# A change to a kernel

A Trainium2 kernel in Tile. Each change is traced through the code before it is run; then its result is given, and at the end why.

## The inputs

The reference program's inputs, by name, type and shape:

~~~text
x: float32 [16, 128, 128]
ctx_1024: float32 [16, 128, 128]
g_xattn: float32 [4]
g_ffn: float32 [4]
L0_xattn_W_proj: float32 [128, 128]
L0_xattn_b_proj: float32 [128]
L0_ffn_Wg: float32 [128, 8]
L0_ffn_W1: float32 [8, 128, 256]
L0_ffn_W2: float32 [8, 128, 256]
L0_ffn_W3: float32 [8, 256, 128]
L1_xattn_gamma_x: float32 [128]
L1_xattn_beta_x: float32 [128]
L1_xattn_gamma_l: float32 [128]
L1_xattn_beta_l: float32 [128]
L1_xattn_Wq: float32 [128, 512]
L1_xattn_Wkv: float32 [128, 1024]
L1_xattn_Wo: float32 [512, 128]
L1_ffn_router_w: float32 [16, 128]
L1_ffn_router_bias: float32 [16]
L1_ffn_up_proj: float32 [16, 128, 64]
L1_ffn_gate_proj: float32 [16, 128, 64]
L1_ffn_down_proj: float32 [16, 64, 128]
L1_ffn_sh_gate: float32 [128, 128]
L1_ffn_sh_up: float32 [128, 128]
L1_ffn_sh_down: float32 [128, 128]
L2_xattn_W_q: float32 [128, 128]
L2_xattn_b_q: float32 [128]
L2_xattn_W_k: float32 [128, 128]
L2_xattn_b_k: float32 [128]
L2_xattn_W_v: float32 [128, 128]
L2_xattn_b_v: float32 [128]
L2_xattn_W_out: float32 [128, 128]
L2_xattn_b_out: float32 [128]
L2_ffn_W_r: float32 [128, 128]
L2_ffn_W_k: float32 [128, 128]
L2_ffn_W_v: float32 [128, 128]
L2_ffn_mu_r: float32 [128]
L2_ffn_mu_k: float32 [128]
L3_xattn_Wq: float32 [128, 128]
L3_xattn_bq: float32 [128]
L3_xattn_Wk: float32 [128, 128]
L3_xattn_bk: float32 [128]
L3_xattn_Wv: float32 [128, 128]
L3_xattn_bv: float32 [128]
L3_xattn_Wo: float32 [128, 128]
L3_xattn_bo: float32 [128]
L3_ffn_Wr: float32 [8, 128]
L3_ffn_W1: float32 [8, 512, 128]
L3_ffn_b1: float32 [8, 512]
L3_ffn_W2: float32 [8, 128, 512]
L3_ffn_b2: float32 [8, 128]
~~~

## The kernel

This version passes the check below. Parts that the changes do not touch are left out, as marked.

~~~python
from contextlib import ExitStack
from functools import partial
from heapq import heappop, heappush
from itertools import count
import numpy as np
import concourse.bass as bass
import concourse.tile as tile
from concourse import mybir
from concourse.masks import make_identity
from concourse._compat import with_exitstack
F32 = mybir.dt.float32
FR = mybir.dt.float32r
BF = mybir.dt.bfloat16
# ... lines 14 to 16 left out
AX = mybir.AxisListType
PSUM = bass.MemoryType.PSUM
DRAM = bass.MemoryType.DRAM
P = 128
B = 16
G = 4
NG = B // G
N = G * P
EPS = 1e-5
BIG = 1e30
SHIFT = 27.375
def _layout(*parts):
    at, out = 0, {}
    for name, n in parts:
        out[name] = (at, n)
# ... lines 32 to 45 stand in the diff
    ("wproj", P), ("wg", 8), ("wo1", 512), ("router", 16), ("wout2", P),
    ("w_r", P), ("w_k", P), ("w_v", P), ("wo3", P), ("wr3", 8),
)
SPLIT = {
    2: _layout(("wq1", 512), ("wk1", 512), ("wkrot1", 512), ("wv1", 512)),
    3: _layout(("gate", 1024), ("up", 1024), ("down", 1024),
               ("sh_gate", P), ("sh_up", P), ("sh_down", P)),
    4: _layout(("wq2", P), ("wk2", P), ("wq3", P), ("wk3", P), ("wv2", P), ("wv3", P)),
}
@with_exitstack
def flamingo_kernel(ctx: ExitStack, tc: tile.TileContext, x_in, ctx_in, const, cols, rows, mats,
                    split2, split3, split4, ffn0, ffn3, fixed, out):
    nc = tc.nc
    keep = ctx.enter_context(tc.tile_pool(name="keep", bufs=1))
    small = ctx.enter_context(tc.tile_pool(name="small", bufs=2))
    grp = ctx.enter_context(tc.tile_pool(name="grp", bufs=2))
    psum = ctx.enter_context(tc.tile_pool(name="psum", bufs=6, space=PSUM))
    dram = ctx.enter_context(tc.tile_pool(name="dram", bufs=1, space=DRAM))
    def s_tile(name, dtype=F32):
        return psum.tile([P, N], dtype, tag="s", name=name)
    def y_tile(name):
        return psum.tile([P, N], F32, tag="y", name=name, bufs=1)
    def c_tile(name, dtype=F32):
        return psum.tile([P, N], dtype, tag="c", name=name, bufs=1)
    def flat(ap):
        return ap.rearrange("p a b -> p (a b)")
    def by(ap, n):
        return ap.rearrange("p (a b) -> p a b", a=n)
    def over(ap, axis, n):
        shape = list(ap.shape)
        shape.insert(axis, n)
        return ap.unsqueeze(axis).to_broadcast(shape)
    def mm3(dst, lhsT, rhs, start=True, stop=True):
        nc.tensor.matmul(dst, lhsT=lhsT[0], rhs=rhs[0], start=start, stop=False)
        nc.tensor.matmul(dst, lhsT=lhsT[1], rhs=rhs[0], start=False, stop=False)
        nc.tensor.matmul(dst, lhsT=lhsT[0], rhs=rhs[1], start=False, stop=stop)
    def part(pair, *at):
        return tuple(t[at] for t in pair)
    def cols_of(pair, at, n):
        return part(pair, slice(None), slice(at, at + n))
# ... lines 86 to 88 left out
    def split_sb(pair, src, copy, rest):
        copy(pair[0], src)
        rest.tensor_sub(pair[1], src, pair[0].bitcast(F32))
        return pair
    def split_ps(pair, src):
        nc.scalar.copy(pair[0], src)
# ... lines 95 to 97 left out
    for g in range(NG):
        x_t.append(keep.tile([P, G, P], F32, tag=f"x{g}", name=f"x{g}"))
    rows_sb = keep.tile([P, N_ROWS], F32, tag="rows", name="rows_sb")
    cols_sb = keep.tile([P, N_COLS], F32, tag="cols", name="cols_sb")
    const_sb = keep.tile([P, N_CONST], F32, tag="const", name="const_sb")
    mats_sb = keep.tile([P, N_MATS], F32, tag="mats", name="mats_sb")
# ... lines 104 to 109 left out
    def const_of(name):
        at, n = CONST[name]
        return const_sb[:, at : at + n]
    def col(name, i=0):
        at = COLS[name][0] + i
        return cols_sb[:, at : at + 1]
    def row(name):
        at, n = ROWS[name]
        return rows_sb[:, at : at + n]
    def mat(name, at=0, n=None):
        first, full = MATS[name]
        return mats_sb[:, first + at : first + at + (full if n is None else n)]
    def loads(pool, src, n, name):
        pair = pair_of(pool, name, name, (P, n))
        def piece(at):
            w = min(n - at, N)
            raw = grp.tile([P, N], F32, tag="raw", name=f"raw_{name}_{at}")[:, :w]
            nc.sync.dma_start(raw, src[:, at : at + w])
            split_sb(cols_of(pair, at, w), raw, nc.scalar.copy, nc.gpsimd)
        return pair, [partial(piece, at) for at in range(0, n, N)]
    def loads_experts(pool, src, name):
        got = [loads(pool, src[e], src.shape[2], f"{name}{e}") for e in range(8)]
        return [p for p, _ in got], [x for _, work in got for x in work]
    def named(layer, pair):
        layout = SPLIT[layer][0]
        def get(name, at=0, n=None):
            first, full = layout[name]
            return cols_of(pair, first + at, full if n is None else n)
        return get
    class Signal:
        def __init__(self):
            self.given, self.flows = False, []
        def give(self):
            self.given = True
            for flow in self.flows:
                spawn(flow)
# ... lines 146 to 149 left out
    def spawn(flow, delay=0.0):
        heappush(queue, (clock["now"] + delay, next(order), flow))
    def run():
        while queue:
            clock["now"], _, flow = heappop(queue)
            got = next(flow, None)
            if isinstance(got, Signal):
                if got.given:
                    spawn(flow)
                else:
                    got.flows.append(flow)
            elif got is not None:
                busy, delay = got
                if busy:
                    clock["free"] = max(clock["now"], clock["free"]) + busy
                    delay += clock["free"] - clock["now"]
                spawn(flow, delay)
    def steps(pieces, busy, delay=0.0):
        for piece in pieces:
            piece()
            yield busy, delay
    def in_turn(pairs, lag):
        got, out = {}, []
# ... lines 173 to 188 left out
    ident = keep.tile([P, P], F32, tag="ident", name="ident")
    make_identity(nc, ident)
    power = keep.tile([P, G], F32, tag="power", name="power")
    nc.gpsimd.memset(power, -0.5)
    ident_b = keep.tile([P, P], BF, tag="identb", name="ident_b")
    nc.vector.tensor_copy(ident_b, ident)
    ones = keep.tile([P, P], F32, tag="ones", name="ones")
    nc.gpsimd.memset(ones, 1.0)
    window = keep.tile([P, P], BF, tag="window", name="window")
    window32 = grp.tile([P, G, P], F32, tag="z", name="window32", bufs=3)[:, 0, :]
    nc.gpsimd.memset(window32, 0.0)
    for sign in (1, -1):
        nc.gpsimd.affine_select(
            out=window32, in_=window32, compare_op=ALU.is_ge, fill=-BIG, base=64,
# ... lines 203 to 208 stand in the diff
        i = layer // 2 + (4 if layer % 2 else 0)
        return gates[:, i : i + 1]
    half_gate5 = keep.tile([P, 1], F32, tag="gate5", name="gate5")
    nc.vector.tensor_scalar(half_gate5, gate(5), 0.5, None, ALU.mult)
    gated = {}
    for layer, name in ((0, "b_proj"), (4, "b_out2"), (6, "b_o3")):
        gated[layer] = keep.tile([P, P], F32, tag=f"gb{layer}", name=f"gb{layer}")
        nc.vector.tensor_scalar(gated[layer], row(name), gate(layer), None, ALU.mult)
    one_mu = keep.tile([P, 2], F32, tag="one_mu", name="one_mu")
    at = COLS["mu_r"][0]
    nc.vector.tensor_scalar(one_mu, cols_sb[:, at : at + 2], -1.0, 1.0, ALU.mult, ALU.add)
# ... lines 220 to 226 left out
    def layernorm(src, name, by_half=False):
        stats = small.tile([P, G, 6], F32, tag="stats", name=f"stats_{name}", bufs=4)
        mv = small.tile([P, G, 2], F32, tag="mv", name=f"mv_{name}", bufs=4)
# ... lines 230 to 233 left out
        rstd = small.tile([P, G], F32, tag="rstd", name=f"rstd_{name}", bufs=4)
        nc.vector.tensor_scalar(rstd, mv[:, :, 1], EPS, None, ALU.add)
# ... lines 236 to 238 left out
        for b in range(G):
# ... lines 240 to 242 left out
            nc.vector.tensor_scalar(
                dst, at, mv[:, b, 0:1], rstd[:, b : b + 1], ALU.subtract, ALU.mult)
        yield 0, 1.5
        return z
    def transposed(src, name, tile_of=c_tile):
        pt = tile_of(f"pt_{name}")
# ... lines 249 to 254 left out
    def normed_parts(pool, g, name, keep_full, bufs=None):
        pt = yield from normed_T(g, name)
        full = None
        if keep_full:
            full = pool.tile([P, N], F32, tag="zT", name=f"zT_{name}", bufs=1)
            nc.scalar.copy(full, pt)
        parts = split_ps(pair_of(pool, "z", f"z_{name}", bufs=bufs), pt)
        yield 0.5, 2.0
        return parts, full
    def add_bias(layer, g):
        nc.gpsimd.tensor_add(x_t[g], x_t[g], over(gated[layer], 1, G))
    def residual(layer, dst, src):
        nc.vector.scalar_tensor_tensor(dst, src, gate(layer), dst, ALU.mult, ALU.add)
    Q_PARTS = ((0, 3, 0, 1), (3, 2, 0, 1), (5, 1, 0, 1))
    K_PARTS = ((0, 3, 0, 0), (3, 2, 1, 0), (5, 1, 2, 0))
    def three_parts(rest, src, dst, sub):
        nc.scalar.copy(dst(0), src)
# ... lines 272 to 274 left out
    def to_parts(pool, src, name):
# ... lines 276 to 278 left out
        store = dram.tile([3, P, N], BF, tag=f"parts_{name}", name=f"partsd_{name}")
        nc.sync.dma_start(store.rearrange("a p t -> p a t"), parts)
        return store
    def to_strips(store, strips, products):
        for half in range(2):
            for i, n, first, step in products:
                src_ap = bass.AP(
                    tensor=store.tensor,
                    offset=store.offset + first * P * N + half * 64 * N,
                    ap=[[step * P * N, n], [8 * N, 8], [1, 8 * N]])
                at = 64 * half + 8 * i
                nc.sync.dma_start(flat(strips[at : at + 8 * n]), src_ap)
    def heads(ap):
        return ap.rearrange("p b (h d) -> p b h d", d=8)
    kept = {}
    def store_values(pool, layer, g, src):
        name = f"{layer}_{g}"
# ... lines 296 to 300 left out
        store = kept["v", layer, g] = dram.tile(
            [P, G, 16, 25], BF, tag=f"v_{name}", name=f"vd{name}")
        nc.sync.dma_start(store, v)
    def store_tile(pool, name, shape, src_of):
        t = pool.tile(shape, F32, tag="out", name=f"out_{name}", bufs=1)
        src_of(t)
        store = dram.tile(shape, F32, tag=f"out_{name}", name=f"outd_{name}")
        nc.sync.dma_start(store, t)
        return store
    def context_sides(pool, g):
        got = {}
        def layer0():
# ... lines 313 to 317 left out
            pt = transposed(cp, f"c0_{g}")
            kept["k", 0, g] = to_parts(pool, pt, f"k0_{g}")
            got["c"] = split_ps(pair_of(pool, "cT", f"cT_{g}", bufs=1), pt)
            store_values(pool, 0, g, c)
        def keys(name, to, bias):
# ... lines 323 to 344 stand in the diff
            self.strips, self.v, self.mx, self.y, self.po = [], {}, {}, {}, {}
            for i in range(2):
                qs = pool.tile([P, 8, N], BF, tag=f"qs{i}", name=f"qs{layer}_{i}", bufs=1)
                ks = pool.tile([P, 8, N], BF, tag=f"ks{i}", name=f"ks{layer}_{i}", bufs=1)
                for r in range(2):
                    nc.sync.dma_start(qs[64 * r + 51 : 64 * r + 52], fixed[0:1])
                    nc.sync.dma_start(ks[64 * r + 48 : 64 * r + 52], fixed[1:5])
                self.strips.append((qs, ks))
        def load(self, g):
            qs, ks = self.strips[g % 2]
            to_strips(kept.pop(("k", self.layer, g)), ks, K_PARTS)
            to_strips(kept.pop(("q", self.layer, g)), qs, Q_PARTS)
            self.v[g] = self.pool.tile([P, G, 16, 25], BF, tag="v", name=f"v{self.layer}_{g}")
            nc.sync.dma_start(self.v[g], kept.pop(("v", self.layer, g)))
        def products(self, g, b, i, r, rows, queries_first, name):
            s = s_tile(f"{name}_{self.layer}_{g}_{b}_{i}_{r}")
            windowed = self.layer == 0
            if windowed:
                nc.tensor.matmul(by(s, 4), lhsT=ident_b, rhs=over(window, 1, 4),
                                 start=True, stop=False)
            at = slice(64 * r, 64 * r + rows)
            a, c = self.strips[g % 2] if queries_first else self.strips[g % 2][::-1]
            for j in range(4):
                tok = (at, 4 * i + j, slice(b * P, b * P + P))
# ... lines 369 to 371 left out
        def maxima(self, g):
            name = f"{self.layer}_{g}"
            def one(b, i, r):
# ... lines 375 to 377 left out
                nc.vector.tensor_reduce(
                    self.mx[g][:, r, 4 * i : 4 * i + 4, b], by(s, 4), AX.X, ALU.max)
            def store():
# ... lines 381 to 383 left out
                nc.vector.tensor_scalar(m3[:, :, 0, :], mx, -1.0, None, ALU.mult)
                nc.vector.scalar_tensor_tensor(
                    rest, mx, -1.0, m3[:, :, 0, :], ALU.mult, ALU.subtract)
                nc.vector.tensor_copy(m3[:, :, 1, :], rest)
                nc.vector.tensor_sub(m3[:, :, 2, :], rest, m3[:, :, 1, :])
                pt = c_tile(f"ptm_{name}", BF)
# ... lines 390 to 393 left out
                nc.vector.tensor_copy(mT, by(pt[:96, : 2 * P], 2))
                kept = dram.tile([2, 96, P], BF, tag=f"m_{name}", name=f"md_{name}")
                nc.sync.dma_start(kept.rearrange("r a q -> a r q"), mT)
                for r in range(2):
                    nc.sync.dma_start(
                        self.strips[g % 2][0][64 * r + 48 : 64 * r + 51],
                        kept[r].rearrange("(a h b) q -> a h (b q)", a=3, b=G))
            return [partial(one, b, i, r)
                    for b in range(G) for i in range(2) for r in range(2)] + [store]
        def attend(self, g, pool_share=1):
            def first(b, i, r):
                name = f"{self.layer}_{g}_{b}_{i}_{r}"
                s = self.products(g, b, i, r, 52, False, "sT")
                p = self.pool.tile([P, N], F32, tag="p", name=f"p_{name}", bufs=3)
                nc.scalar.activation(p, s, AF.Exp, scale=8 ** -0.5)
                ph = self.pool.tile([P, N], F16, tag="ph", name=f"ph_{name}", bufs=4)
                nc.scalar.activation(ph, s, AF.Exp, scale=8 ** -0.5)
# ... lines 411 to 413 left out
            def second(b, i, r, parts):
                name = f"{self.layer}_{g}_{b}"
                if (i, r) == (0, 0):
                    self.po[g, b] = s_tile(f"po_{name}")
                po = self.po[g, b][:, : 16 * 25].rearrange("p (h d) -> p h d", d=25)
# ... lines 419 to 437 left out
        def finish(self, g):
# ... lines 439 to 443 left out
            po = c_tile(f"po2_{name}")
# ... lines 445 to 477 left out
    def top2(l, n_experts, given_probs, rev, name):
        shape = [P, G, n_experts]
        w = small.tile([P, 16, G], F32, tag="w", name=f"w_{name}")
        picked, best = [], []
        for i in range(2):
            m = small.tile([P, G], F32, tag=f"m{i}", name=f"m_{name}_{i}")
            nc.vector.tensor_reduce(m, l, AX.X, ALU.max)
            eq = small.tile(shape, F32, tag=f"eq{i}", name=f"eq_{name}_{i}")
            nc.vector.tensor_tensor(eq, l, over(m, 2, n_experts), ALU.is_ge)
            nc.vector.tensor_mul(eq, eq, over(rev, 1, G))
            rm = small.tile([P, G], F32, tag="rm", name=f"rm_{name}_{i}")
            nc.vector.tensor_reduce(rm, eq, AX.X, ALU.max)
            one = small.tile(shape, F32, tag=f"one{i}", name=f"one_{name}_{i}")
# ... lines 491 to 497 left out
        den = small.tile([P, G], F32, tag="den", name=f"den_{name}")
# ... lines 499 to 516 left out
    def router(zT, weights, n_experts, name):
        po = by(c_tile(f"lg_{name}")[:, : G * n_experts], G)
# ... lines 519 to 558 left out
    class Layer1:
        def __init__(self, pool, w):
            self.pool, self.w, self.got = pool, w, {}
# ... lines 562 to 569 left out
        def experts(self, g):
            z_stored, pw = [], {}
            def weights(e):
                if e < 8:
                    pw[e] = self.pool.tile([P, N], F32, tag="pw", name=f"pw1_{g}_{e}", bufs=3)
                    nc.sync.dma_start(pw[e], z_stored[1][e : e + 1].to_broadcast([P, N]))
            def up(e, c):
                if (e, c) == (0, 0):
                    z_stored[:] = self.got.pop(g)
                    self.got[g] = y_tile(f"py1_{g}")
                    weights(0)
                    weights(1)
                parts = glu(self.pool, z_stored[0], cols_of(self.w[e], c * P, P),
                            cols_of(self.w[e], 256 + c * P, P), pw[e], f"1_{g}_{e}_{c}")
                if c:
                    weights(e + 2)
                return parts
            def down(e, c, h):
                mm3(self.got[g], cols_of(self.w[e], 512 + c * P, P), h,
                    start=(e == 0 and c == 0), stop=(e == 7 and c == 1))
            return in_turn([(partial(up, e, c), partial(down, e, c))
                            for e in range(8) for c in range(2)], 2)
        def finish(self, g):
            return from_channels(self.pool, 1, g, self.got.pop(g))
    class Layer2:
        def __init__(self, pool, w):
            self.pool, self.w, self.got = pool, w, {}
            self.pool2 = None
            self.begun, self.projected = signals(), signals()
# ... lines 599 to 617 left out
        def values(self, g, c):
            def one(b):
                if b == 0:
                    self.got[g, c // 2, "v"] = self.pool.tile(
                        [P, G, 2, 4, 65], F32, tag="v", name=f"v2_{g}_{c}", bufs=2)
                    nc.gpsimd.memset(self.got[g, c // 2, "v"][:, :, :, :, 64:65], 1.0)
                s = s_tile(f"v_{g}_{c}_{b}")
                for i, kind in enumerate("xl"):
                    mm3(s[:, i * 256 : i * 256 + 256],
                        cols_of(self.got[g, kind], b * P, P), self.w("wv1", c * P, 256))
                nc.scalar.copy(self.got[g, c // 2, "v"][:, b, :, :, 0:64],
                               s.rearrange("p (i h d) -> p i h d", i=2, d=64))
            return [partial(one, b) for b in range(G)]
# ... lines 631 to 646 left out
                nc.vector.tensor_mul(kf, by(s, G), over(const_of("cos"), 1, G))
# ... lines 648 to 650 left out
                nc.vector.tensor_mul(rot, by(s, G), over(const_of("sin"), 1, G))
# ... lines 652 to 654 left out
        def attend(self, g, c):
            pool, scale = self.pool, 64 ** -0.5
            def scores(b2, r):
# ... lines 658 to 678 left out
            def weigh(b2, r, pT):
                name = f"2_{g}_{c}_{b2}_{r}"
                if (c % 2, b2, r) == (0, 0, 0):
                    self.got[g, c // 2, "y"] = self.pool2.tile([P, G, 4, 64], F32, tag="yv", name=f"y2_{g}_{c}",
                                                 bufs=1)
                h = 2 * (c % 2) + r
                po = by(s_tile(f"po_{name}")[:, : 2 * 65], 2)
                for j in range(2):
                    for kb in range(2):
                        nc.tensor.matmul(
                            po[:, j, :], lhsT=pT[:, (2 * j + kb) * P : (2 * j + kb) * P + P],
                            rhs=self.got[g, c // 2, "v"][:, 2 * b2 + j, kb, h, :],
                            start=(kb == 0), stop=(kb == 1))
                rec = small.tile([P, 2], F32, tag="rec2", name=f"rec_{name}", bufs=3)
                nc.vector.reciprocal(rec, po[:, :, 64])
                nc.vector.tensor_mul(self.got[g, c // 2, "y"][:, 2 * b2 : 2 * b2 + 2, h, :],
                                     po[:, :, 0:64], over(rec, 2, 64))
            units = [(b2, r) for b2 in range(2) for r in range(2)]
            return units, scores, turn, weigh
        def attended(self, g):
            got, seq = {}, []
            for c in range(4):
                units, scores, turn, weigh = self.attend(g, c)
# ... lines 702 to 710 left out
        def out(self, g, half):
            def one(b2):
# ... lines 713 to 722 left out
                po = by(s_tile(f"po2_{name}")[:, : 2 * P], 2)
                for j in range(2):
                    for i in range(2):
                        nc.tensor.matmul(
                            po[:, j, :], lhsT=yT[:, (2 * j + i) * P : (2 * j + i) * P + P],
                            rhs=mat("wo1", (2 * half + i) * P, P), start=(i == 0), stop=(i == 1))
                residual(2, x_t[g][:, 2 * b2 : 2 * b2 + 2, :], po)
            return [partial(one, b2) for b2 in range(2)]
    class Layer3:
        def __init__(self, pool, w):
            self.pool, self.w, self.got = pool, w, {}
        def begin(self, g):
            z, zT = yield from normed_parts(self.pool, g, f"3_{g}", True)
            l = small.tile([P, G, 16], F32, tag="l16", name=f"l3_{g}")
            nc.vector.tensor_add(
                l, router(zT, mat("router"), 16, f"3_{g}"), over(row("router_bias"), 1, G))
            w = top2(l, 16, False, const_of("rev16"), f"3_{g}")
# ... lines 740 to 742 left out
        def experts(self, g):
            pool, w = self.pool, self.w
            got, pw = [], {}
            def weights(e):
                if e < 8:
                    pw[e] = pool.tile([P, N], F32, tag="pw", name=f"pw3_{g}_{e}", bufs=3)
                    for i in range(2):
                        nc.sync.dma_start(
                            pw[e][64 * i : 64 * i + 64],
                            got[1][2 * e + i : 2 * e + i + 1].to_broadcast([64, N]))
            def up(e):
                if e < 0:
                    got[:] = self.got.pop(g)
                    self.got[g] = y_tile(f"py3_{g}")
                    weights(0)
                    weights(1)
                    return glu(pool, got[0], w("sh_gate"), w("sh_up"), None, f"3_{g}_s")
                parts = glu(pool, got[0], w("gate", e * P, P), w("up", e * P, P), pw.pop(e),
                            f"3_{g}_{e}")
                weights(e + 2)
                return parts
            def down(e, h):
                mm3(self.got[g], w("sh_down") if e < 0 else w("down", e * P, P), h,
                    start=(e < 0), stop=(e == 7))
            return in_turn([(partial(up, e), partial(down, e)) for e in range(-1, 8)], 2)
        def finish(self, g):
            return from_channels(self.pool, 3, g, self.got.pop(g))
    class Layer4(Attend16):
        def __init__(self, pool, w, w_out):
            super().__init__(pool, 4, w_out)
            self.w = w
        def queries(self, g):
            pool = self.pool
            z, _ = yield from normed_parts(pool, g, f"4_{g}", False, 1)
            add_bias(4, g)
            s = c_tile(f"q4_{g}")
            mm3(s, self.w("wq2"), z)
            q = pool.tile([P, N], F32, tag="kq", name=f"q4s_{g}", bufs=1)
            nc.scalar.activation(q, s, AF.Identity, bias=col("b_q2"))
            yield 0.7, 1.0
            kept["q", 4, g] = to_parts(pool, q, f"q4_{g}")
            yield 0, 2.5
    class Layer5:
        def __init__(self, pool):
            self.pool, self.got = pool, {}
        def mix(self, g):
# ... lines 789 to 791 left out
            nc.scalar.copy(flat(zT), pt)
            mixed = []
            for i, name in enumerate(("mu_r", "mu_k")):
                m = pool.tile([P, G, P], F32, tag=f"mix{i}", name=f"mix_{g}_{i}")
                nc.gpsimd.memset(m[:, :, 0:1], 0.0)
                nc.vector.tensor_scalar(
                    m[:, :, 1:P], zT[:, :, 0 : P - 1], one_mu[:, i : i + 1], None, ALU.mult)
# ... lines 799 to 818 stand in the diff
            nc.vector.scalar_tensor_tensor(r, r, 1.0, by(pv, G), ALU.add, ALU.mult)
# ... lines 820 to 911 stand in the diff
        def __init__(self, pool, w):
            self.pool, self.w, self.got, self.acc = pool, w, {}, {}
        def begin(self, g):
            z, zT = yield from normed_parts(self.pool, g, f"7_{g}", True)
            po = router(zT, mat("wr3"), 8, f"7_{g}")
            m = small.tile([P, G], F32, tag="m7", name=f"m7_{g}")
            nc.vector.tensor_reduce(m, po, AX.X, ALU.max)
            l = small.tile([P, G, 8], F32, tag="l", name=f"l7_{g}")
            nc.vector.tensor_sub(l, po, over(m, 2, 8))
            nc.scalar.activation(l, l, AF.Exp)
            den = small.tile([P, G], F32, tag="d7", name=f"d7_{g}")
            nc.vector.tensor_reduce(den, l, AX.X, ALU.add)
            nc.vector.reciprocal(den, den)
            nc.vector.tensor_mul(l, l, over(den, 2, 8))
            w = top2(l, 8, True, const_of("rev8"), f"7_{g}")
# ... lines 927 to 929 left out
        def experts(self, g):
            pool, got = self.pool, {}
            def up(e, c):
                if (e, c) == (0, 0):
                    got["z"], got["stored"] = self.got.pop(g)
                    self.acc[g] = pool.tile([P, G, P], F32, tag="acc", name=f"acc7_{g}")
                name = f"7_{g}_{e}_{c}"
                s = s_tile(f"h7_{name}")
                mm3(s, cols_of(self.w[e], c * P, P), got["z"])
                h = pool.tile([P, N], F32, tag="h", name=f"h_{name}", bufs=4)
                nc.scalar.activation(h, s, AF.Gelu, bias=col("b1", 4 * e + c))
                return split_sb(
                    pair_of(pool, "h", f"hs_{name}", bufs=5), h,
                    nc.scalar.copy if c % 2 else nc.vector.tensor_copy,
                    nc.gpsimd if c % 2 else nc.vector)
            def down(e, c, h):
                if c == 0:
                    pw = got["pw"] = pool.tile([P, N], F32, tag="pw", name=f"pw7_{g}_{e}", bufs=2)
                    nc.sync.dma_start(pw, got["stored"][e : e + 1].to_broadcast([P, N]))
                    got["py"] = (s_tile if e % 2 else y_tile)(f"py7_{g}_{e}")
                mm3(got["py"], cols_of(self.w[e], 512 + c * P, P), h, start=(c == 0), stop=(c == 3))
                if c < 3:
                    return
                acc = flat(self.acc[g])
                y = acc if e == 0 else pool.tile([P, N], F32, tag="yw", name=f"yw_{g}_{e}")
                nc.vector.scalar_tensor_tensor(
                    y, got["py"], col("b2", e), got["pw"], ALU.add, ALU.mult)
                if e:
                    nc.gpsimd.tensor_add(acc, acc, y)
            return in_turn([(partial(up, e, c), partial(down, e, c))
                            for e in range(8) for c in range(4)], 3)
        def finish(self, g):
            residual(7, x_t[g], by(transposed(self.acc.pop(g), f"y7_{g}"), G))
            nc.sync.dma_start(tokens_of(out, g), x_t[g])
# ... lines 964 to 973 stand in the diff
        signal.give()
    w4pool = open_pool("w4", 1)
    w1pool = open_pool("w1", 1)
    f = open_pool("f1")
    a = open_pool("a0", side="right")
    w4, work4 = loads(w4pool, split4, SPLIT[4][1], "w4_")
    w4 = named(4, w4)
    def first_part():
        nonlocal f, a
        l0 = Layer0(a, 0, mat("wproj"))
        prepared, fin0, routed1, fin1 = (signals() for _ in range(4))
# ... lines 985 to 987 left out
        def prepare():
            for g in range(NG):
# ... lines 990 to 995 left out
                if g == 1:
                    yield from steps(work4, 0, 1.5)
                    for side in (0, 1):
                        yield from steps(sides[side][1:], 2.0, 6.0)
                if g > 1:
                    yield from steps(sides[g][1:], 2.0, 6.0)
# ... lines 1002 to 1007 stand in the diff
        l0.flows(prepared, after0, 0.44)
        spawn(steps(work1, 0, 1.6), 16.0)
        spawn(experts(l1, routed1, fin1, 2.0))
        yield fin0[3]
        a.release()
        w2pool = open_pool("w2", 1, side="right")
        a = open_pool("a2", side="right")
        w2, work2 = loads(w2pool, split2, SPLIT[2][1], "w2_")
        spawn(steps(work2, 0, 2.0))
        l2 = Layer2(a, named(2, w2))
        yield fin1[0]
        yield 0, 10.0
        spawn(l2.begin(0))
        yield l2.begun[0]
        yield from steps(l2.values(0, 0) + l2.project(0, 0), 1.5)
        yield fin1[3]
        f.release()
        w1pool.release()
        yield from second_part(l2, w2pool)
    def second_part(l2, w2pool):
        nonlocal f, a
        w3pool = open_pool("w3", 1)
        f = open_pool("f3")
        b2 = l2.pool2 = open_pool("b2", side="right")
        w3, work3 = loads(w3pool, split3, SPLIT[3][1], "w3_")
        spawn(steps(work3, 0, 6.0))
# ... lines 1034 to 1042 stand in the diff
                spawn(l2.begin(g + 1), 10.0)
            units = l2.attended(g)
            for i in range(len(units)):
                units[i]()
                yield 1.9, 0
                if i in (1, 5, 9):
                    yield from steps(l2.project(g, i // 4 + 1), 0.9)
                if i == 9:
                    l2.projected[g].give()
                if 5 <= i < 9:
                    l2.values(g, 2)[i - 5]()
# ... lines 1054 to 1057 left out
                if more and i == 14:
                    yield l2.begun[g + 1]
                    later = l2.project(g + 1, 0) + l2.values(g + 1, 0)
                if more and i >= 14:
                    yield from steps(later[: 2], 1.2)
                    later = later[2:]
            yield from steps(l2.out(g, 1), 1.3)
# ... lines 1065 to 1070 stand in the diff
        yield from third_part(w3pool, fin3)
    def third_part(w3pool, fin3):
# ... lines 1073 to 1078 stand in the diff
            for g in range(NG):
                yield fin3[g]
                yield from l4.queries(g)
# ... lines 1082 to 1091 stand in the diff
        l4.flows(prepared, after4, 0.22)
        yield fin3[3]
# ... lines 1094 to 1117 stand in the diff
            pool.release()
    spawn(first_part())
    run()
def _constants():
    p = np.arange(P)
    half = 32
    inv = (1.0 / np.float32(10000.0) ** (np.arange(0, 64, 2, dtype=np.float32) / np.float32(64)))
    theta = np.arange(P, dtype=np.float32)[None, :] * inv.astype(np.float32)[:, None]
    angles = np.tile(theta, (4, 1))
    sign = np.where(p % 64 < half, -1.0, 1.0)[:, None]
    parts = {
# ... lines 1129 to 1134 stand in the diff
    return np.concatenate([parts[n].astype(np.float32) for n in CONST], axis=1)
def _fixed():
    rows = np.ones((5, 8, N), np.float32)
    rows[0] = SHIFT
    return rows.astype(mybir.dt.np(BF))
def _packed(inputs):
    a = {k: np.asarray(v) for k, v in inputs.items()}
    cat = np.concatenate
    def by_rows(w):
        return w.reshape(-1, P, w.shape[1]).transpose(1, 0, 2).reshape(P, -1)
    def by_half(w):
        return w.reshape(8, 2, 8, -1).transpose(1, 2, 0, 3).reshape(P, -1)
    wk = a["L1_xattn_Wkv"][:, :512]
    rot = wk.reshape(P, 8, 2, 32)[:, :, ::-1].reshape(P, 512)
    cols = {
        "gamma_x": a["L1_xattn_gamma_x"], "beta_x": a["L1_xattn_beta_x"],
# ... lines 1151 to 1162 stand in the diff
        "wproj": a["L0_xattn_W_proj"].T, "wg": a["L0_ffn_Wg"],
        "wq1": a["L1_xattn_Wq"], "wk1": wk, "wkrot1": rot, "wv1": a["L1_xattn_Wkv"][:, 512:],
        "wo1": by_rows(a["L1_xattn_Wo"]),
        "router": a["L1_ffn_router_w"].T,
        "up": a["L1_ffn_up_proj"].transpose(1, 0, 2).reshape(P, 1024),
# ... lines 1168 to 1172 left out
        "wv2": by_half(a["L2_xattn_W_v"].T),
        "wout2": a["L2_xattn_W_out"].T,
        "w_r": a["L2_ffn_W_r"].T, "w_k": a["L2_ffn_W_k"].T, "w_v": a["L2_ffn_W_v"].T,
        "wq3": a["L3_xattn_Wq"], "wk3": by_half(a["L3_xattn_Wk"]), "wv3": by_half(a["L3_xattn_Wv"]),
        "wo3": a["L3_xattn_Wo"], "wr3": a["L3_ffn_Wr"].T,
# ... lines 1178 to 1193 left out
    for i, (layout, _) in SPLIT.items():
        out[f"split{i}"] = cat([mats[n] for n in layout], axis=1)
    return {**out, "ffn0": ffn0, "ffn3": ffn3, "fixed": _fixed()}
def kernel(**inputs):
# ... lines 1198 to 1201 left out
    for name, a in _packed(inputs).items():
        a = np.ascontiguousarray(a)
# ... lines 1204 to 1206 left out
    args.append(nc.dram_tensor("out_0_dram", (B, P, P), F32, kind="ExternalOutput").ap())
# ... lines 1208 to 1211 left out
~~~

## The check

Each version is built for the chip and then run in the instruction-level simulator with its race detector on. The run must end, and the outputs must be finite and agree with the reference within bounds. A version can fail by a data race, a semaphore race, a deadlock, NaN or inf, wrong values, a read of memory that it has not written, or a refusal by the build. The simulator fills memory that was never written with NaN and refuses most reads of bytes that still belong to an earlier tile. Tile gives a tile its slot at its first write; tiles of one tag take their slots in the order in which the code first writes them, while other ready work may be reordered; a deadlock over slots is found when the kernel is built. The race detector takes semaphore waits and drains, with what follows from them, as order. Queue order serves between TensorE's matmuls and transposes, except in the row-tile case below; on another engine it does not order a compute instruction's write after an earlier compute instruction's read, whatever the distance. It also counts as data races, when nothing orders them, two engines on one PSUM bank and 32-partition quadrant, reads included; two matmuls from different row tiles of one tiling mode into one bank and quadrant; and two Pool instructions in which different Q7 cores both read or both write the same 16 partitions, the cores being counted from each operand's start partition. A wait on an engine's compute instruction covers its earlier compute instructions. Most reads of SBUF or PSUM bytes last written under another tensor's name are refused, padding included.

## Change 1, to the kernel above

~~~diff
--- before.py
+++ after.py
@@ -32,14 +32,14 @@
         at += n
     return out, at
 CONST, N_CONST = _layout(
-    ("rev8", 8), ("rev16", 16), ("revlag", P), ("cos", P), ("sin", P),
+    ("rev8", 8), ("rev16", 16), ("revlag", P), ("left", 8), ("cos", P), ("sin", P),
 )
 COLS, N_COLS = _layout(
     ("gamma_x", 1), ("beta_x", 1), ("gamma_l", 1), ("beta_l", 1), ("b_q2", 1), ("b_k2", 1),
-    ("mu_r", 1), ("mu_k", 1), ("b_q3", 1), ("b_k3", 1), ("b1", 32), ("b2", 8),
+    ("mu_r", 1), ("mu_k", 1), ("b_q3", 1), ("b_k3", 1), ("b_v3", 1), ("b1", 32), ("b2", 8),
 )
 ROWS, N_ROWS = _layout(
-    ("g_xattn", 4), ("g_ffn", 4), ("b_proj", P), ("b_out2", P), ("b_v2", P), ("b_v3", P),
+    ("g_xattn", 4), ("g_ffn", 4), ("b_proj", P), ("b_out2", P), ("b_v2", P),
     ("b_o3", P), ("router_bias", 16),
 )
 MATS, N_MATS = _layout(
@@ -203,6 +203,15 @@
             pattern=[[-sign, P]], channel_multiplier=sign,
         )
     nc.vector.tensor_copy(window, window32)
+    backwards = keep.tile([P, P], F32, tag="backwards", name="backwards")
+    nc.gpsimd.memset(backwards, 0.0)
+    nc.gpsimd.affine_select(
+        out=backwards, in_=backwards, compare_op=ALU.not_equal, fill=1.0, base=1 - P,
+        pattern=[[1, P]], channel_multiplier=1,
+    )
+    batch = keep.tile([P, 2 * B - 1], F32, tag="batch", name="batch")
+    nc.gpsimd.memset(batch, 0.0)
+    nc.gpsimd.memset(batch[:, B - 1 : B], 1.0)
     gates = keep.tile([P, 8], F32, tag="gates", name="gates")
     nc.scalar.activation(gates, rows_sb[:, 0:8], AF.Tanh)
     def gate(layer):
@@ -323,22 +332,34 @@
             s = s_tile(f"{to}_{g}")
             mm3(s, w4(name), got["c"])
             return lambda t: nc.scalar.activation(t, s, AF.Identity, bias=col(bias))
-        def values(name, to, bias):
-            s = s_tile(f"{to}_{g}")
+        def values4(t):
+            s = s_tile(f"v4_{g}")
             for b in range(G):
-                mm3(s[:, b * P : b * P + P], cols_of(got["c"], b * P, P), w4(name))
-            return lambda t: nc.vector.tensor_add(t, by(s, G), over(row(bias), 1, G))
+                mm3(s[:, b * P : b * P + P], cols_of(got["c"], b * P, P), w4("wv2"))
+            nc.vector.tensor_add(t, by(s, G), over(row("b_v2"), 1, G))
         def layer4():
             k = pool.tile([P, N], F32, tag="kq", name=f"k4s_{g}", bufs=1)
             keys("wk2", "k4", "b_k2")(k)
             kept["k", 4, g] = to_parts(pool, k, f"k4_{g}")
             v = pool.tile([P, G, P], F32, tag="kq", name=f"v4s_{g}", bufs=1)
-            values("wv2", "v4", "b_v2")(v)
+            values4(v)
             store_values(pool, 4, g, v)
         def layer6():
             kept["k", 6, g] = store_tile(pool, f"k6_{g}", [P, N], keys("wk3", "k6", "b_k3"))
-            kept["v", 6, g] = store_tile(pool, f"v6_{g}", [P, G, P], values("wv3", "v6", "b_v3"))
-        return [layer0, layer4, layer6]
+        def values6():
+            vT = pool.tile([P, N], F32, tag="kq", name=f"v6T_{g}", bufs=1)
+            keys("wv3", "v6", "b_v3")(vT)
+            po = s_tile(f"vo6_{g}")
+            for b in range(G):
+                at = slice(b * P, b * P + P)
+                nc.tensor.matmul(po[:, at], lhsT=vT[:, at], rhs=mat("wo3"), start=True, stop=True)
+            v = pool.tile([P, N], F32, tag="kq", name=f"vo6s_{g}", bufs=1)
+            nc.scalar.copy(v, po)
+            pb = s_tile(f"vb6_{g}")
+            nc.tensor.matmul(pb, lhsT=backwards, rhs=v, start=True, stop=True)
+            kept["v", 6, g] = store_tile(
+                pool, f"v6_{g}", [P, N], lambda t: nc.vector.tensor_copy(t, pb))
+        return [layer0, layer4, layer6, values6]
     class Attend16:
         def __init__(self, pool, layer, w_out):
             self.pool, self.layer, self.w_out = pool, layer, w_out
@@ -799,20 +820,20 @@
                 nc.vector.scalar_tensor_tensor(m, zT, col(name), m, ALU.mult, ALU.add)
                 mixed.append(m)
             yield 0.5, 4.0
-            pk = c_tile(f"k5_{g}")
+            pk = s_tile(f"k5_{g}")
             nc.tensor.matmul(pk, lhsT=mat("w_k"), rhs=flat(mixed[1]), start=True, stop=True)
             k = pool.tile([P, N], F32, tag="k", name=f"k5s_{g}")
             nc.scalar.activation(k, pk, AF.Relu)
-            nc.gpsimd.tensor_mul(k, k, k)
+            nc.vector.tensor_mul(k, k, pk)
             yield 0.9, 0
-            pr = c_tile(f"r5_{g}")
+            pr = s_tile(f"r5_{g}")
             for b in range(G):
                 nc.tensor.matmul(pr[:, b * P : b * P + P], lhsT=mixed[0][:, b, :],
                                  rhs=mat("w_r"), start=True, stop=True)
             r = pool.tile([P, G, P], F32, tag="r", name=f"r5s_{g}")
             nc.scalar.activation(flat(r), pr, AF.Tanh, scale=0.5)
             yield 0.9, 1.0
-            pv = c_tile(f"v5_{g}")
+            pv = s_tile(f"v5_{g}")
             for b in range(G):
                 at = slice(b * P, b * P + P)
                 nc.tensor.matmul(pv[:, at], lhsT=k[:, at], rhs=mat("w_v"), start=True, stop=True)
@@ -820,92 +841,89 @@
             nc.vector.scalar_tensor_tensor(x_t[g], r, half_gate5, x_t[g], ALU.mult, ALU.add)
             yield 0.9, 1.5
     class Layer6:
-        def __init__(self, pool, pool2, w):
-            self.pool, self.pool2, self.w, self.got = pool, pool2, w, {}
+        def __init__(self, pool, w):
+            self.pool, self.w = pool, w
             self.scores = dram.tile([B, P, 2 * P], F32, tag="scores", name="scores")
-            self.lags = dram.tile([B, P, P], F32, tag="lags", name="lags")
-            self.mean = pool.tile([P, B, P], F32, tag="mean", name="mean")
-            self.shut = pool.tile([P, P], F32, tag="shut", name="shut")
-        @staticmethod
-        def skewed(t, g, pitch, per_batch):
-            return bass.AP(tensor=t.tensor, offset=t.offset + g * G * per_batch,
-                           ap=[[pitch, P], [per_batch, G], [1, P]])
+            self.lags = dram.tile([B, 2 * P], F32, tag="lags", name="lags")
+            self.sums = y_tile("sums6")[:B, :P]
         def score(self, g):
-            pool2 = self.pool2
-            kT = pool2.tile([P, N], F32, tag="kT", name=f"kT6_{g}")
+            pool = self.pool
+            kT = pool.tile([P, N], F32, tag="kT", name=f"kT6_{g}")
             nc.sync.dma_start(kT, kept.pop(("k", 6, g)))
-            z, _ = yield from normed_parts(pool2, g, f"6_{g}", False)
+            z, _ = yield from normed_parts(pool, g, f"6_{g}", False)
             add_bias(6, g)
-            s = c_tile(f"q6_{g}")
+            s = s_tile(f"q6_{g}")
             mm3(s, self.w("wq3"), z)
-            qT = pool2.tile([P, N], F32, tag="qT", name=f"qT6_{g}")
+            qT = pool.tile([P, N], F32, tag="qT", name=f"qT6_{g}")
             nc.scalar.activation(qT, s, AF.Identity, bias=col("b_q3"))
             yield 0.7, 1.0
-            ps = c_tile(f"s6_{g}")
+            ps = s_tile(f"s6_{g}")
             for b in range(G):
                 at = slice(b * P, b * P + P)
                 nc.tensor.matmul(ps[:, at], lhsT=qT[:, at], rhs=kT[:, at], start=True, stop=True)
-            s = pool2.tile([P, G, P], F32, tag="mix0", name=f"s6s_{g}")
+            s = pool.tile([P, G, P], F32, tag="qT", name=f"s6s_{g}")
             nc.vector.tensor_copy(s, by(ps, G))
             for r in range(2):
                 nc.sync.dma_start(
                     self.scores[g * G : (g + 1) * G, :, r * P : r * P + P].rearrange(
                         "b i t -> i b t"), s)
-            d = pool2.tile([P, G, P], F32, tag="mix1", name=f"d6_{g}")
-            nc.sync.dma_start(d, self.skewed(self.scores, g, 2 * P + 1, 2 * P * P))
-            yield 0.9, 7.0
-            pm = c_tile(f"m6_{g}")
-            nc.tensor.matmul(pm, lhsT=ones, rhs=flat(d), start=True, stop=True)
-            nc.scalar.mul(flat(self.mean[:, g * G : (g + 1) * G, :]), pm, 1.0 / P)
+            d = pool.tile([P, G, P], F32, tag="kT", name=f"d6_{g}")
+            nc.sync.dma_start(d, bass.AP(
+                tensor=self.scores.tensor, offset=self.scores.offset + g * G * 2 * P * P,
+                ap=[[2 * P + 1, P], [2 * P * P, G], [1, P]]))
+            yield 0.9, 8.0
+            for b in range(G):
+                i = g * G + b
+                nc.tensor.matmul(self.sums, lhsT=batch[:, B - 1 - i : 2 * B - 1 - i],
+                                 rhs=d[:, b, :], start=(i == 0), stop=(i == B - 1))
             yield 0.9, 1.0
         def choose(self):
             pool = self.pool
-            left = pool.tile([P, P], F32, tag="left", name="left")
-            nc.vector.tensor_reduce(left, self.mean.rearrange("p b u -> p u b"), AX.X, ALU.add)
-            for i in range(5):
-                m = small.tile([P, 1], F32, tag="tm", name=f"tm_{i}")
-                nc.vector.tensor_reduce(m, left, AX.X, ALU.max)
-                eq = pool.tile([P, P], F32, tag="teq", name=f"teq_{i}")
-                nc.vector.scalar_tensor_tensor(
-                    eq, left, m, const_of("revlag"), ALU.is_ge, ALU.mult)
-                rm = small.tile([P, 1], F32, tag="trm", name=f"trm_{i}")
-                nc.vector.tensor_reduce(rm, eq, AX.X, ALU.max)
-                one = pool.tile([P, P], F32, tag="tone", name=f"tone_{i}")
-                nc.vector.tensor_scalar(one, eq, rm, None, ALU.is_equal)
-                nc.vector.scalar_tensor_tensor(left, one, -BIG, left, ALU.mult, ALU.add)
+            def tile_of(name, n=P):
+                return pool.tile([B, n], F32, tag=f"ch_{name}", name=f"ch_{name}")
+            mean = tile_of("mean")
+            nc.vector.tensor_scalar(mean, self.sums, 1.0 / P, None, ALU.mult)
+            total = c_tile("total6")[:B, :P]
+            nc.tensor.matmul(total, lhsT=ones[:B, :B], rhs=mean, start=True, stop=True)
+            best = tile_of("best", 8)
+            nc.vector.max(best, total)
+            fifth = best[:, 4:5]
+            above, n_above = tile_of("above"), tile_of("n", 1)
             nc.vector.tensor_scalar(
-                self.shut, left, -BIG / 2, -BIG, ALU.is_ge, ALU.mult)
-        def weigh(self, g):
-            a = self.pool2.tile([P, G, P], F32, tag="s", name=f"a6_{g}")
-            nc.vector.tensor_add(
-                a, self.mean[:, g * G : (g + 1) * G, :], over(self.shut, 1, G))
-            m = small.tile([P, G], F32, tag="am", name=f"am_{g}")
-            nc.vector.tensor_reduce(m, a, AX.X, ALU.max)
-            nc.vector.tensor_sub(a, a, over(m, 2, P))
-            nc.scalar.activation(a, a, AF.Exp)
-            den = small.tile([P, G], F32, tag="ad", name=f"ad_{g}")
-            nc.vector.tensor_reduce(den, a, AX.X, ALU.add)
+                above, total, fifth, None, ALU.is_gt, ALU.add, accum_out=n_above)
+            equal = tile_of("equal")
+            nc.vector.scalar_tensor_tensor(
+                equal, total, fifth, const_of("revlag")[:B], ALU.is_equal, ALU.mult)
+            ties = tile_of("ties", 8)
+            nc.vector.max(ties, equal)
+            nc.vector.scalar_tensor_tensor(
+                ties, const_of("left")[:B], n_above, ties, ALU.is_equal, ALU.mult)
+            last = tile_of("last", 1)
+            nc.vector.tensor_reduce(last, ties, AX.X, ALU.max)
+            nc.vector.scalar_tensor_tensor(above, equal, last, above, ALU.is_ge, ALU.add)
+            nc.vector.tensor_scalar(above, above, BIG, -BIG, ALU.mult, ALU.add)
+            nc.vector.tensor_add(mean, mean, above)
+            m = tile_of("m", 1)
+            nc.vector.tensor_reduce(m, mean, AX.X, ALU.max)
+            nc.vector.tensor_scalar(mean, mean, m, None, ALU.subtract)
+            den = tile_of("den", 1)
+            nc.scalar.activation(mean, mean, AF.Exp, accum_out=den)
             nc.vector.reciprocal(den, den)
-            nc.vector.tensor_mul(a, a, over(den, 2, P))
-            nc.sync.dma_start(
-                self.lags[g * G : (g + 1) * G].rearrange("b i t -> i b t"), a)
-            mix = self.pool2.tile([P, G, P], F32, tag="d", name=f"mix6_{g}")
-            nc.sync.dma_start(mix, self.skewed(self.lags, g, P - 1, P * P))
-            v = self.pool2.tile([P, G, P], F32, tag="kT", name=f"v6_{g}")
+            weights = pool.tile([B, 2, P], F32, tag="ch_w", name="ch_w")
+            nc.vector.tensor_scalar(weights, over(mean, 1, 2), den, None, ALU.mult)
+            nc.sync.dma_start(self.lags, weights.rearrange("b r u -> b (r u)"))
+        def weigh(self, g, pool):
+            mix = pool.tile([P, G, P], F32, tag="mix", name=f"mix6_{g}")
+            nc.sync.dma_start(mix, bass.AP(
+                tensor=self.lags.tensor, offset=self.lags.offset + g * G * 2 * P + 1,
+                ap=[[1, P], [2 * P, G], [1, P]]))
+            v = pool.tile([P, N], F32, tag="v6", name=f"v6_{g}")
             nc.sync.dma_start(v, kept.pop(("v", 6, g)))
-            yield 0, 5.0
-            pa = s_tile(f"pa6_{g}")
-            for b in range(G):
-                nc.tensor.matmul(pa[:, b * P : b * P + P], lhsT=v[:, b, :],
-                                 rhs=mix[:, b, :], start=True, stop=True)
-            aT = self.pool2.tile([P, N], F32, tag="qT", name=f"aT6_{g}")
-            nc.scalar.copy(aT, pa)
-            yield 0.9, 1.0
+            yield 0, 2.5
             po = s_tile(f"po6_{g}")
             for b in range(G):
                 at = slice(b * P, b * P + P)
-                nc.tensor.matmul(po[:, at], lhsT=aT[:, at], rhs=mat("wo3"),
-                                 start=True, stop=True)
+                nc.tensor.matmul(po[:, at], lhsT=mix[:, b, :], rhs=v[:, at], start=True, stop=True)
             residual(6, x_t[g], by(po, G))
             yield 0.9, 1.2
     class Layer7:
@@ -964,10 +982,13 @@
             yield 0.5, 1.0
     def open_pool(name, bufs=2, side="left"):
         return tc.alloc_tile_pool(name=name, bufs=bufs, side=side, reuse_waits="tile")
-    def experts(layer, ready, finished, busy):
+    WAIT3 = 8.0
+    def experts(layer, ready, finished, busy, wait=lambda: 0.0):
         for g in range(NG):
             yield ready[g]
-            yield from steps(layer.experts(g), busy)
+            for piece in layer.experts(g):
+                piece()
+                yield busy, wait()
             spawn(then(layer.finish(g), finished[g]))
     def then(flow, signal):
         yield from flow
@@ -1002,6 +1023,8 @@
         def after0(g):
             yield from l0.finish(g)
             fin0[g].give()
+            if g > 1:
+                yield fin1[g - 2]
             yield from l1.begin(g)
             routed1[g].give()
         spawn(prepare())
@@ -1034,9 +1057,12 @@
         l3 = Layer3(f, named(3, w3))
         routed3, fin3 = signals(), signals()
         def after2(g):
+            if g > 1:
+                yield fin3[g - 2]
             yield from l3.begin(g)
             routed3[g].give()
-        spawn(experts(l3, routed3, fin3, 2.0))
+        pace = [WAIT3]
+        spawn(experts(l3, routed3, fin3, 2.0, lambda: pace[0]))
         for g in range(NG):
             more = g < NG - 1
             if more:
@@ -1065,6 +1091,7 @@
             if more:
                 yield from steps(later, 1.2)
             spawn(after2(g))
+        pace[0] = 0.0
         b2.release()
         a.release()
         w2pool.release()
@@ -1073,6 +1100,8 @@
         nonlocal f, a
         a = open_pool("a4", side="right")
         l4 = Layer4(a, w4, mat("wout2"))
+        f5 = open_pool("f5", 1, side="right")
+        l5 = Layer5(f5)
         prepared, scored, opened = signals(), signals(), Signal()
         got = {}
         def prepare():
@@ -1082,10 +1111,13 @@
                 prepared[g].give()
         def after4(g):
             yield from l4.finish(g)
+            yield from l5.mix(g)
             if g == NG - 1:
+                f5.release()
                 a.release()
             yield opened
-            yield from got[5].mix(g)
+            if g:
+                yield scored[g - 1]
             yield from got[6].score(g)
             scored[g].give()
         spawn(prepare())
@@ -1094,24 +1126,25 @@
         f.release()
         w3pool.release()
         w7pool = open_pool("w7", 1)
-        f = open_pool("f5", 1)
-        got[5] = Layer5(f)
-        l6 = got[6] = Layer6(f, f, w4)
+        f = open_pool("f6", 1)
+        l6 = got[6] = Layer6(f, w4)
         opened.give()
         w7, work7 = loads_experts(w7pool, ffn3, "e7_")
         spawn(steps(work7, 0, 4.0))
         yield scored[3]
         l6.choose()
-        b6 = l6.pool2 = open_pool("b6", side="right")
+        b6 = open_pool("b6", side="right")
         f7 = open_pool("f7", side="right")
         l7 = Layer7(f7, w7)
         routed7, fin7 = signals(), signals()
         def after6(g):
-            yield from l6.weigh(g)
+            yield from l6.weigh(g, b6)
+            if g > 1:
+                yield fin7[g - 2]
             yield from l7.begin(g)
             routed7[g].give()
         for g in range(NG):
-            spawn(after6(g), 5.0 * g)
+            spawn(after6(g), 2.5 + 3.0 * g)
         spawn(experts(l7, routed7, fin7, 1.3))
         yield fin7[3]
         for pool in (f7, b6, f, w7pool, w4pool):
@@ -1129,6 +1162,7 @@
         "rev8": np.tile(8 - np.arange(8), (P, 1)),
         "rev16": np.tile(16 - np.arange(16), (P, 1)),
         "revlag": np.tile(P - (-np.arange(P)) % P, (P, 1)),
+        "left": np.tile(4 - np.arange(8), (P, 1)),
         "cos": np.cos(angles),
         "sin": np.sin(angles) * sign,
     }
@@ -1151,12 +1185,12 @@
         "gamma_l": a["L1_xattn_gamma_l"], "beta_l": a["L1_xattn_beta_l"],
         "b_q2": by_half(a["L2_xattn_b_q"]), "b_k2": by_half(a["L2_xattn_b_k"]),
         "mu_r": a["L2_ffn_mu_r"], "mu_k": a["L2_ffn_mu_k"],
-        "b_q3": a["L3_xattn_bq"], "b_k3": a["L3_xattn_bk"],
+        "b_q3": a["L3_xattn_bq"], "b_k3": a["L3_xattn_bk"], "b_v3": a["L3_xattn_bv"],
         "b1": a["L3_ffn_b1"].reshape(32, P).T, "b2": a["L3_ffn_b2"].T,
     }
     rows = {
         "g_xattn": a["g_xattn"], "g_ffn": a["g_ffn"], "b_proj": a["L0_xattn_b_proj"],
-        "b_out2": a["L2_xattn_b_out"], "b_v2": a["L2_xattn_b_v"], "b_v3": a["L3_xattn_bv"],
+        "b_out2": a["L2_xattn_b_out"], "b_v2": a["L2_xattn_b_v"],
         "b_o3": a["L3_xattn_bo"], "router_bias": a["L1_ffn_router_bias"],
     }
     mats = {
~~~

### Trace

1. Hunks in order.
- Layouts: `CONST` gains `left` (8), `COLS` gains `b_v3`, `ROWS` loses `b_v3`; `_constants` and `_packed` follow.
- New `keep` tiles `backwards` [128,128] and `batch` [128,31], written on GpSimd.
- `context_sides`: `values4`, new `values6` (SBUF tags `kq`, `out`; PSUM tag `s`).
- `Layer5.mix`: `pk`, `pr`, `pv` move from tag `c` to `s`; the square becomes `tensor_mul(k, k, pk)` on VectorE.
- `Layer6`: `lags` [16,256]; `sums` on PSUM tag `y`; tags `qT`, `kT` reused for `s`, `d`; new `choose`; `weigh` with a new skew.
- `experts`: `wait`, `pace`; `after0`, `after2`, `after6` yield on `fin[g-2]`.
- `third_part`: pool `f5` on the right, `mix` before `opened`, `scored[g-1]`, pool `f6` with bufs 1.

2. `batch` and `backwards`. Is a second GpSimd write ordered? Both are writes to one Tile tile, so Tile adds the wait between them; both start at partition 0, so core k also keeps its own 16 partitions. `batch[:, 15-i : 31-i]` has its 1 at position i: i=0 takes columns 15..30, i=7 columns 8..23 (1 at 7), i=15 columns 0..15. For `backwards`, the expression is p+j-127, and `not_equal` keeps 0 except where j=127-p. Both are written before any layer flow starts.

3. `values6`, tag `kq`, bufs=1. Does `v` wait on something that waits on `v`? `vT` is read by four matmuls into `po`. `v` is first written by `nc.scalar.copy(v, po)`, after those matmuls, and `po` has a slot of its own in `s`. No cycle arises. `po[token, o]` = Σ_c vT[c,token]·wo3[c,o]. `wv3` is packed `by_half`, as `wk3` is, and serves as lhsT like it. `b_v3` is now per output channel, which is the partition. `pb[m]` = v[127-m]. The callers use `sides[g][1:]`, which takes in the fourth entry.

4. `mix`. relu(x)·x equals relu(x)². One input is in SBUF and one in PSUM, which the Trainium skill, page "PSUM — Partial Sum Buffer", allows: at most one tensor input from PSUM. The VectorE read of `pk` depends on `k`, written by the ScalarE Relu that read `pk`, so the two engines are not on the bank together.

5. `score` in `f6`, bufs=1. `s` takes tag `qT` and is first written after the `ps` matmuls that last read `qT`. `d` takes tag `kT`; its DMA follows the matmuls that read `kT`. For g+1, `kT` needs `d` of g released. `yield scored[g - 1]` puts the `sums` matmuls of g ahead of it in code order. `normed_parts` without `bufs` in a one-slot pool was already so in `f5`, and `z` of g is last read by `mm3` of g, so the slot is free for g+1. The skew's last element for g=3 is 12·32768+127·257+3·32768+127 = 15·32768+32766, below 16·32768. Both halves r=0,1 are written first.

6. `sums`, tag `y`, one slot. It is created after `yield fin3[3]`, and its first write (g=0, b=0, `start=True`) follows the last reader of `py3_3`. The 16 matmuls write partitions 0..15, columns 0..127. `stop` falls at i=15, and the `scored` chain keeps the order i=0..15. No other tile shares the bank. The next `y` tile, `py7_0_0`, comes after `choose` reads `sums`. Row i holds Σ_p d[p,i,u], and 1/P makes it the old mean.

7. `choose`, values. `total` = ones[16,16]ᵀ·mean, the batch sum on all 16 rows. `best` is taken as the eight largest in descending order, as `best[:, 4:5]` supposes; the Trainium skill does not say the order. With distinct values `n_above`=4, and `left` = 4,3,2,1,0,… does not hold 4 at the fifth place: it equals 4 at index 0. Index 0 is the needed one: with 4 above, one tie is taken, and `last`=ties[0], the `revlag` value (1..128) of the fifth lag. With `n_above`=2, index 2 is picked and three ties are taken, which totals five. `equal >= last` adds 1 on those lags; then 1·BIG−BIG=0 and 0·BIG−BIG=−BIG. `mean−m` stays finite, Exp gives 0 on shut lags, and `den` ≥ 1.

8. `choose`, legality. `tensor_scalar(above, total, fifth, None, is_gt, add, accum_out=n_above)` has one PSUM input and an fp32 accumulator. Whether the builder takes `add` as the reduction with a `None` second scalar is builder behaviour, and nothing printed refuses it. All operands start at partition 0. `total` is read only by VectorE, after its matmul. Each `ch_` tag is its own slot. `over(mean, 1, 2)` is [16,2,128] and matches `weights`; the DMA fills all of `lags`.

9. `weigh`, indices. `mix[p,b,j]` = lags[4g+b][1+p+j]. The largest offset, at g=3, is 3072+1+127+768+127 = 4095, the last of 16·256. Overlap is on the source side only. The output is out[j,o] = Σ_p w[(1+p+j)%128]·v[127−p,o]; with t=127−p the weight is w[(j−t)%128]. The old skew had pitch 127 over identical rows: element 127p+j, column (j−p)%128, with p the value token and j the output token. The two agree, and `wo3` is only applied earlier, which is linear.

10. Flow order. Does any new `yield` block for ever? `fin1[g-2]` needs only `routed1[g-2]`, given by an earlier `after0`; `fin3` and `fin7` follow the same chain. `scored[g-1]` needs `opened`, given after `fin3[3]`. For `pace`, `wait()` returns 8.0 until the loop ends and changes only the emission order. Tag `y` is the risk there: `py3_{g+1}` may be written in code before `finish(g)` reads `py3_g`. `finish(g)` is spawned without delay and `down` lags `up` by 2 pieces; `from_channels` is left out.

11. Pool release. `after4(3)` releases `f5` then `a` after its own `mix`. Could an earlier group's `mix` still allocate from `f5`? Each `mix` runs the same yields, and groups start in turn, so g=2 ends first unless `flows` spawns them out of order; `flows` is left out. The release order is last-opened first on the right, and `b6`, `f7` open after `scored[3]`.

12. Space. PSUM stays 6+1+1 banks. Moving `mix` and `score` to `s` adds short-lived tiles, each with its readers written within the same step. In SBUF, `f5` (five 2 KiB tags) now lives beside `a4`, `w3` and `f3`, and `keep` grows by about 640 B. `f6` drops the 8 KiB `mean`. The total cannot be formed, as many tile shapes are left out.

13. Weighing. No fault was followed to a failure. What stays open is SBUF room while `f5` overlaps layer 3, a slot cycle from the new emission order, and the accumulator form in step 8; each would show at build. The riskiest new access is `kT` of g+1 entering the single slot that `d` of g holds, closed by `yield scored[g - 1]`. Next is the `mix` read ending exactly at element 4095 of `lags`. The forecast is a pass.

Verdict before the run: it passes the check (chance of passing: 66 in 100).

### Result

The version passed the check.

## Why change 1 passed

A near version deadlocked:

~~~text
DeadlockException: Deadlock detected!
Tile z_7_2_H_11668 (needed by I-11670, InstTensorCopy from kernel.py::94) is waiting for a slot of tag 'zH' of pool 'f7' (bufs=2); all of that tag's slots are held by z_7_0_H_11514, z_7_1_H_11594.
Tile lg_7_2_11677 (needed by I-11678, InstMatmult from kernel.py::541) is waiting for a slot of tag 'c' of pool 'psum' (bufs=1); all of that tag's slots are held by pt_7_2_11661.
Tile py7_0_2_11959 (needed by I-11960, InstMatmult from kernel.py::79) is waiting for a slot of tag 'y' of pool 'psum' (bufs=1); all of that tag's slots are held by py7_0_0_11839.
[cut]
~~~

From that version to this one:

~~~diff
--- before.py
+++ after.py
@@ -1140,4 +1140,6 @@
         def after6(g):
             yield from l6.weigh(g, b6)
+            if g > 1:
+                yield fin7[g - 2]
             yield from l7.begin(g)
             routed7[g].give()
~~~

The weak place is tag `zH` of pool `f7`, which has two slots (message; `open_pool` defaults to `bufs=2`). `l7.begin(g)` writes one `z` tile per group, and that tile is held until the last `mm3(s, cols_of(self.w[e], c * P, P), got["z"])` of `experts(g)`. The rule comes from the code and the message: with both slots of a two-slot tag held, a third tile waits until the readers of one of the two holders finish.

The change starts groups closer together (`2.5 + 3.0 * g` for `5.0 * g`) and shortens `weigh`. The earlier version had no wait on `fin7[g - 2]` and passed. By the printed delays its `begin(2)` also came before the last reader of z_7_0: `after6(2)` started at 10.0, while `experts(0)` has 32 pairs of pieces and each piece takes 1.3. So a third `z` tile that waits is not yet a deadlock, and why the earlier order did not close a cycle is not shown.

In the near version z_7_2_H_11668 waits on z_7_0_H_11514 and z_7_1_H_11594. Its source pt_7_2_11661 therefore keeps the single `c` slot, which blocks lg_7_2_11677. Meanwhile group 0's experts stand still: py7_0_2_11959 waits on py7_0_0_11839 for `y`, so z_7_0 is never freed. The ids suggest that `begin(2)` was written ahead of group 0's first `down`. The message is cut, so the link holding py7_0_0 is not shown. Tile finds this while building, so no program results.

`if g > 1: yield fin7[g - 2]` closes it. `fin7[0]` is given only after every piece of `experts(0)` and `finish(0)` is written, so all readers of z_7_0 precede z_7_2 in code.

On a chip. No chip run of this version is shown, and a pass in the simulator leaves that open.

The trace in hindsight. Steps 5 to 9 closed the values, bounds and `f6` slots. Step 10 asked only whether `fin7[g - 2]` can block, and missed that it guards `zH` in `f7`; step 13 ranked `kT` as riskiest instead.

Step 10, "needs only `routed1[g-2]`", is false: `experts` runs the groups in turn, so it needs `routed1[0]` to `routed1[g-2]`. Step 12, "`keep` grows by about 640 B", is false: `rows_sb` loses 512 B, so 512+124+32+4−512 = 160 B before padding.

Steps 10, 11 and 12 rested on left-out lines, step 7 on a guessed order of `max`, and step 8 on guessed builder behaviour. The pass settles SBUF room, slot cycles and the `accum_out` form for the build, and the order of `max` in the simulator only.

To carry over. When a change shortens the delays between per-group flows in a Tile kernel, count for each tag how many groups' tiles are first written before the earliest one's last reader is written. Compare that count with `bufs` and find the line that caps it. A count above `bufs` can make a tile wait; it deadlocks only when the holder's readers depend on what waits.
